# A change to a kernel

A Trainium2 kernel in raw Bass. Each change is traced through the code before it is run; then its result is given, and at the end why.

## The inputs

From the reference program:

~~~python
kernel_name = 'mk_gnn_preln_d1_gnn_r32_e59da9'
_drawn_inputs = setup_inputs
def setup_inputs(seed: int=0):
    np.random.seed(seed)
    _w = jnp.asarray
    def _rec_inputs():
        import jax
        import jax.numpy as jnp
        _gk = jax.random.key(seed)
        x = -0.0003713 + 1 * jax.random.normal(jax.random.fold_in(_gk, 1), (50000, 128), jnp.float32)
        src = jax.random.randint(jax.random.fold_in(_gk, 2), (25000,), 0, 50000, jnp.int32)
        dst = jax.random.randint(jax.random.fold_in(_gk, 3), (25000,), 0, 50000, jnp.int32)
        _o = jnp.argsort(dst, stable=True)
        src = src[_o]
        dst = dst[_o]
        edge_type_64 = jax.random.randint(jax.random.fold_in(_gk, 12), (25000,), 0, 64, jnp.int32)
        return (x, src, dst, edge_type_64)
    x, src, dst, edge_type_64 = _rec_inputs()
    def _L0_gnn_setup():
        import jax, jax.numpy as jnp
        import numpy as np
        N_HOPS = 3
        N_ENTITIES = 3125
        EMB = 128
        N_EDGES = 18750
        N_REL = 64
        key = jax.random.key(seed)
        k1, k2, k3, k4, k5, k6 = jax.random.split(key, 6)
        entity_emb = jax.random.normal(k1, (N_ENTITIES, EMB), dtype=jnp.float32)
        edge_emb = jax.random.normal(k2, (N_REL, EMB), dtype=jnp.float32)
        q_w = jax.random.normal(k3, (EMB, EMB), dtype=jnp.float32) * (1.0 / np.sqrt(EMB))
        k_w = jax.random.normal(k4, (EMB, EMB), dtype=jnp.float32) * (1.0 / np.sqrt(EMB))
        edge_index = jax.random.randint(k5, (2, N_EDGES), 0, N_ENTITIES, dtype=jnp.int64)
        edge_type = jax.random.randint(k6, (N_EDGES,), 0, N_REL, dtype=jnp.int64)
        return {'entity_emb': entity_emb, 'edge_emb': edge_emb, 'q_w': q_w, 'k_w': k_w, 'edge_index': edge_index, 'edge_type': edge_type, 'mess_dropout': 0}
    _L0_gnn_all = _L0_gnn_setup()
    _L0_gnn_in = {k: v for k, v in _L0_gnn_all.items() if k in ('edge_emb', 'q_w', 'k_w')}
    del _L0_gnn_all
    return {'x': x, 'src': src, 'dst': dst, 'edge_type_64': edge_type_64, 'L0_gnn_edge_emb': _L0_gnn_in['edge_emb'], 'L0_gnn_q_w': _L0_gnn_in['q_w'], 'L0_gnn_k_w': _L0_gnn_in['k_w']}
def setup_inputs(seed=0):
    import zlib
    import numpy as np
    out = dict(_drawn_inputs(seed))
    spreads = {}
    factors = {}
    for name, (base, spread) in spreads.items():
        noise = np.random.default_rng([zlib.crc32(name.encode()), seed]).standard_normal(out[name].shape)
        drawn = base * np.exp(spread * noise) if base else spread * noise
        out[name] = jnp.asarray(drawn.astype(out[name].dtype))
    for name, factor in factors.items():
        out[name] = (out[name] * factor).astype(out[name].dtype)
    return out
~~~

## The kernel

This version passes the check below. Parts that the changes do not touch are left out, as marked.

~~~python
from contextlib import ExitStack
import concourse.bass as bass
from concourse import mybir
F32 = mybir.dt.float32
I32 = mybir.dt.int32
U8 = mybir.dt.uint8
BF16 = mybir.dt.bfloat16
ALU = mybir.AluOpType
ACT = mybir.ActivationFunctionType
# ... lines 10 to 15 stand in the diff
Q = NT // 2
GT = 4
NG = NT // GT
NP = NG // 2
TS = 5
RS = 4
GH = NG // 2
NB = 5
LAG = NB + 1
DE = 16
NDE = 13
XE = 3
EROWS = P * DE
SC = 256
# ... lines 30 to 37 stand in the diff
EPS = 1e-5
PADKEY = 65536.0
NOSEG = 200.0
NTYPES_PAD = 64.0
LN_SUM, LN_DIF, LN_Q, LN_A, LN_Y, LN_RS, LN_NB = range(7)
# ... lines 43 to 50 left out
CARRY_AT = [SOFT_AT[h] + (h > 0) + -(-Q // PARTS[h]) + 1 for h in range(HOPS)]
# ... lines 52 to 54 left out
def sums_at(h, s):
    n = s - CARRY_AT[h]
    if n < 0 or s >= STEPS[h] - 1:
# ... lines 58 to 63 stand in the diff
def sums_before(h):
    return range(sums_first(h), min(sums_first(h) + 5, GH))
def sums_left(h):
    return range(sums_before(h).stop, GH)
def parts_left(h, j):
    left = sums_left(h)
    each = -(-Q // len(left))
    n = j - left.start
    return range(n * each, min((n + 1) * each, Q))
def gnn_kernel(nc, x, src, dst, etype, edge_emb, q_w, k_w, out):
    ctx = ExitStack()
    with ctx:
        def sb(name, shape, dt=F32):
            return ctx.enter_context(nc.sbuf_tensor(name, shape, dt))
        def sem(name):
            return ctx.enter_context(nc.semaphore(name))
        def dram(name, shape, dt=F32):
# ... lines 81 to 96 stand in the diff
        thT = sb("thT", [P, 2 * GT, D])
        wr = sb("wr", [P, 2 * GT, D])
        ohT = sb("ohT", [P, 2, GT * P])
        typ = sb("typ", [P, 2, GT * P], U8)
        junk = sb("junk", [P, GT, D], BF16)
        sqj = sb("sqj", [P, GT, D], BF16)
        ident = sb("ident", [P, P])
# ... lines 104 to 109 left out
        stats = sb("stats", [P, 4 * GT + DE, 6])
        lns = [sb(f"lns{u}", [P, 7, 4 * GT + DE]) for u in range(2)]
        dstats = stats[:, 0:DC, :]
        dlns = lns[0][:, :, 0:DC]
        minus1 = sb("minus1", [1, 1])
        onesr = sb("onesr", [1, P])
        gf = sb("gf", [Q, 2, R], BF16)
# ... lines 117 to 124 stand in the diff
        G_, WGF, WGB, GN, GNEG, WGFN, WGBN, GNNEG = range(8)
        lcol = sb("lcol", [P, NT])
        hidx = sb("hidx", [P, NT], I32)
        tidx = sb("tidx", [P, NT], I32)
        lidx = sb("lidx", [P, NT], I32)
        mfl = sb("mfl", [P, 2, NT], BF16)
        invc = sb("invc", [P, NT])
# ... lines 132 to 134 left out
        wcol = sb("wcol", [P, NT])
        wfl = sb("wfl", [P, Q, 2])
        bcg = sb("bcg", [P, 3, NT], BF16)
        ssq = sb("ssq", [P, 2, NB * GT])
        nwt = sb("nwt", [P, 4, NB * GT])
        nsc = sb("nsc", [P, NB * GT])
# ... lines 141 to 146 left out
        fxr = sb("fxr", [Q, 2, D])
# ... lines 148 to 155 left out
        flat = rt[:, :, :].rearrange("p n f -> p (n f)")
# ... lines 157 to 173 left out
        LH, LT, LS, LL, LF, LB, LSP = range(7)
        lx = [early(4 + k, P) for k in range(7)]
# ... lines 176 to 184 stand in the diff
        one_in = [hr[:, (2 + w) * GT:(3 + w) * GT, :] for w in range(2)]
        two_in = [hd[:, w * GT:(w + 1) * GT, :] for w in range(2)]
        ps = [ctx.enter_context(nc.psum_tensor(f"ps{i}", [P, GT, D], F32)) for i in range(8)]
        def bank(k):
            return ps[k][:, :, :].rearrange("p n f -> p (n f)")
        B_TR, B_KW, B_Z, B_REL, B_T, B_S = 0, 1, 2, 4, 5, 7
        S_LIN, S_ROW, S_CAR, S_W, S_FIX, S_COL = 0, 128, 328, 332, 200, 456
        def row(k):
            return bank(B_S)[0:1, S_ROW + k * Q:S_ROW + (k + 1) * Q]
        def col(k, n=P):
            return bank(B_S)[0:n, S_COL + k:S_COL + k + 1]
        s_ld = sem("s_ld")
# ... lines 197 to 202 stand in the diff
        s_dve = sem("s_dve")
        s_srt = sem("s_srt")
        s_xp = sem("s_xp")
        s_go = sem("s_go")
        s_idx = sem("s_idx")
        s_wr = sem("s_wr")
        s_rd = sem("s_rd")
        s_bc = sem("s_bc")
        s_seg = sem("s_seg")
        s_segp = sem("s_segp")
# ... lines 213 to 217 left out
        s_cy = [sem(f"s_cy{b}") for b in range(2)]
        s_t = [sem(f"s_t{r}") for r in range(TS)]
# ... lines 220 to 225 left out
        s_rs = [sem(f"s_rs{r}") for r in range(RS)]
        s_rl = [sem(f"s_rl{r}") for r in range(RS)]
        s_ac = sem("s_ac")
        s_as = [sem(f"s_as{r}") for r in range(TS)]
        s_lc = [sem(f"s_lc{r}") for r in range(TS)]
        s_rt = sem("s_rt")
# ... lines 232 to 239 left out
        s_sq = sem("s_sq")
        s_nr = sem("s_nr")
        s_ag = sem("s_ag")
        s_cs = sem("s_cs")
        s_fl = [sem(f"s_fl{r}") for r in range(2)]
        s_sc = [sem(f"s_sc{r}") for r in range(RS)]
        s_xd = [sem(f"s_xd{u}") for u in range(2)]
        s_od = [sem(f"s_od{u}") for u in range(2)]
# ... lines 248 to 253 stand in the diff
        s_de = sem("s_de")
        s_pace = sem("s_pace")
        block = ctx.enter_context(nc.Block())
# ... lines 257 to 263 stand in the diff
            return g // n + 1
        def slot_total(r, n):
            return len(range(r, NG, n))
        def t_value(h, g):
            r = g % TS
            if h == 0:
                return 2 * GT * 16 * uses(g, TS)
            return (2 + h - 1) * GT * 16 * slot_total(r, TS) + GT * 16 * uses(g, TS)
        dense_at = {}
# ... lines 273 to 282 stand in the diff
            return a[r0:r0 + DROWS, :].rearrange("(p j) f -> p j f", p=P)
        def early_rows(a, c):
            return a[c * EROWS:(c + 1) * EROWS, :].rearrange("(p j) f -> p j f", p=P)
        @block.sync
        def _(sp):
            sp.wait_ge(s_zero, 1)
            for t, a in zip(raws, (src, dst, etype)):
                sp.dma_start(t[0:Q, 0:2 * R], a[0:E].rearrange("(p c) -> p c", c=2 * R)).then_inc(s_ld, 16)
# ... lines 291 to 293 left out
            sp.wait_ge(s_go, 1)
            sp.dma_start(hs_d[0:1].rearrange("(a b) -> a b", a=1), minus1[:, :]).then_inc(s_wr, 16)
            sp.dma_start(hs_d[1:32769].rearrange("(p c) -> p c", c=SC), kbuf[0]).then_inc(s_wr, 16)
            sp.dma_start(vs_d.rearrange("(p c) -> p c", c=SC), vbuf).then_inc(s_wr, 16)
            sp.wait_ge(s_wr, 48)
            hs_v = bass.AP(tensor=hs_d.tensor, offset=0, ap=[[R, Q], [R * Q, 2], [1, R + 2]])
# ... lines 300 to 308 stand in the diff
                    sp.wait_ge(s_oh, g - 1)
                sp.dma_start(typ[0:NREL, g % 2, :],
                             typ_d[g * GT * P:(g + 1) * GT * P].rearrange("(a b) -> a b", a=1).broadcast_to([NREL, GT * P])
# ... lines 312 to 314 left out
            def load_early(c):
                if c < NDE:
                    if c >= XE:
                        sp.wait_ge(s_oe[c % XE], 16 * (c // XE))
                    sp.dma_start(xe[c % XE], early_rows(x, c)).then_inc(s_xe[c % XE], 16)
# ... lines 320 to 328 stand in the diff
                if c >= 2:
                    sp.wait_ge(s_od[c % 2], 16 * (c // 2))
                sp.dma_start(xd[c % 2], dense_rows(x, c)).then_inc(s_xd[c % 2], 16)
            def store_out(c):
                sp.wait_ge(s_do, c + 1)
                if c == ND - 1:
                    sp.wait_ge(s_od[(c - 1) % 2], 16 * ((c - 1) // 2 + 1))
                sp.dma_start(dense_rows(out, c), xd[c % 2]).then_inc(s_od[c % 2], 16)
            def dense(what, h, s, back):
                if (what, h, s - back) in dense_at:
                    store_out(dense_at[what, h, s - back])
                if (what, h, s) in dense_at:
                    load_x(dense_at[what, h, s] + 1)
# ... lines 342 to 357 stand in the diff
                        load_last(j - LAG + 2)
                else:
                    if j >= LAG:
                        store_agg(h, j - LAG)
                    dense("sums", h, j, 1)
            for h in range(HOPS):
                if h > 0:
                    sp.wait_ge(s_cs, 16 * NG * h)
                    def load_rel(g):
                        if g < NG:
                            if g >= RS:
                                sp.wait_ge(s_rt, h * NG + g - RS + 1)
                            sp.dma_start(flat2(ring(relr, g, RS)), rel_d[g]).then_inc(s_rl[g % RS], 16)
                    def load_agg(g):
# ... lines 372 to 378 stand in the diff
                    load_rel(2)
                    load_rel(3)
                for s in range(STEPS[h]):
                    if h == 0:
                        load_early(s + 1)
                        if s + 1 < NU:
                            for g in UNITS[s + 1]:
                                load_types(g)
# ... lines 387 to 393 stand in the diff
                            for g in UNITS[s]:
                                sp.wait_ge(s_rele, g + 1)
                                sp.dma_start(rel_d[g], flat2(ring(relr, g, RS))).then_inc(s_rs[g % RS], 16)
                    else:
                        load_agg(s + 2)
                        load_rel(s + 4)
                        dense("edges", h, s, 2)
# ... lines 401 to 406 left out
                if h == 0:
                    for r in range(RS):
                        sp.wait_ge(s_rs[r], 16 * slot_total(r, RS))
                    for r in range(TS):
                        sp.wait_ge(s_as[r], 16 * slot_total(r, TS))
# ... lines 412 to 416 left out
                for j in range(GH, NG):
                    sums(h, j)
                if h < HOPS - 1:
                    for g in range(NG - LAG, NG):
                        store_agg(h, g)
                else:
# ... lines 423 to 429 stand in the diff
                sp.wait_ge(s_oe[u], 16 * len(range(u, NDE, XE)))
        @block.gpsimd
        def _(pool):
            G = nc.gpsimd
            def pool_wait(sem_, value):
                pool.wait_ge(sem_, value)
                pool.sem_inc(s_pace, 1)
            G.memset(ident[:, :], 1.0).then_inc(s_const, 1)
            G.iota(pcol[:, :], pattern=[[0, 1]], base=0, channel_multiplier=1,
                   allow_small_or_imprecise_dtypes=True).then_inc(s_const, 1)
            pool.wait_ge(s_const, 2)
            G.affine_select(ident[:, :], ident[:, :], pattern=[[1, P]], base=0, channel_multiplier=-1,
                            compare_op=ALU.is_equal, fill=0.0).then_inc(s_const, 1)
            for k in range(1, 8):
# ... lines 444 to 487 stand in the diff
            class Chain:
                at = 0
                def note(self, ins):
                    self.at = self.at + 1
                    ins.then_inc(s_dve, 1)
                def join(self):
                    dve.wait_ge(s_dve, self.at)
                def __call__(self, ins):
                    self.note(ins)
                    self.join()
            ch = Chain()
            ch.note(V.memset(raws[0], int(PADKEY)))
            ch.note(V.memset(raws[1], 0))
            ch(V.memset(raws[2], 0))
# ... lines 502 to 509 stand in the diff
                    ch.note(ins)
                    done = ch.at
                    if between:
                        between.pop(0)()
                    dve.wait_ge(s_dve, done)
# ... lines 515 to 540 left out
            def dense_out(c):
                dve.wait_ge(s_dh, c + 1)
                V.scalar_tensor_tensor(flat2(xd[c % 2]), flat2(hd), 3.0, flat2(xd[c % 2]), ALU.mult, ALU.add).then_inc(s_do, 1)
# ... lines 544 to 583 left out
            for k in range(1, LOGN + 1):
                apply_sign(kbuf[at], k - 1)
                apply_sign(kbuf[at], k)
                if k > 8:
                    dve.sem_inc(s_srt, 1)
# ... lines 589 to 596 left out
                    dve.sem_inc(s_srt, 1)
# ... lines 598 to 605 left out
            dve.sem_inc(s_go, 1)
            segs = [0]
            def to_pe():
                dve.sem_inc(s_seg, 1)
                segs[0] += 1
                dve.wait_ge(s_segp, segs[0])
# ... lines 612 to 626 left out
            dve.sem_inc(s_idx, 1)
            ch(V.tensor_scalar(vi, vi, NREL - 1, None, ALU.bitwise_and))
            ch(V.tensor_copy(ty8[:, :, 0:R], vi))
            dve.sem_inc(s_go, 1)
# ... lines 631 to 636 left out
            ch.note(V.tensor_scalar(seg0, gf[:, :, :], -1.0, 1.0, ALU.mult, ALU.add))
            ch(V.memset(seg0f, 1.0))
# ... lines 639 to 649 stand in the diff
            ch.note(V.memset(gf[:, :, 0:1], 0.0))
            ch(V.memset(gb[:, :, R - 1:R], 0.0))
            ch.note(V.tensor_scalar(gfn[:, :, :], gf[:, :, :], BIG, -BIG, ALU.mult, ALU.add))
            ch(V.tensor_scalar(gbn[:, :, :], gb[:, :, :], BIG, -BIG, ALU.mult, ALU.add))
            to_pe()
            flags = bank(4)[0:1, :]
            ch.note(V.tensor_copy(keyc[:, :], col(0, Q)))
# ... lines 657 to 712 left out
            def softmax(h, b):
                dve.wait_ge(s_att, h * NG + (b + 1) * GH)
# ... lines 715 to 740 left out
                V.tensor_tensor(wfl[:, :, 1], wcol[:, half], mfl[:, 1, half], ALU.mult).then_inc(s_wf, 1)
            def carries(h, b):
# ... lines 743 to 757 left out
                if b == 0 and h > 0:
                    dve.wait_ge(s_cy[1], 32 * h)
                if b == 1:
                    dve.wait_ge(s_cy[0], 32 * (h + 1))
                V.tensor_copy(fxr[:, :, :].rearrange("p k f -> p (k f)"), bank(B_S)[0:Q, S_FIX:S_FIX + 2 * D]).then_inc(s_fix, 1)
            def weights(h, j):
                if h == 0 and j == 0:
                    dve.wait_ge(s_bc, 16)
                if j >= 2:
# ... lines 767 to 800 stand in the diff
                    if (j - LAG) % NB == 0:
                        norms(h, (j - LAG) // NB)
                    scale(h, j - LAG)
                dense("sums", h, j, 1)
            def early_out(c):
                dve.wait_ge(s_he, c + 1)
                V.scalar_tensor_tensor(flat2(xe[c % XE]), flat2(he), 3.0, flat2(xe[c % XE]), ALU.mult, ALU.add).then_inc(s_de, 1)
# ... lines 808 to 812 left out
            def product(h, g):
                if h == 0:
                    if g == GH:
                        for u in range(XE):
                            dve.wait_ge(s_oe[u], 16 * len(range(u, NDE, XE)))
                    dve.wait_ge(s_rele, g + 1)
# ... lines 819 to 828 stand in the diff
                def score(t):
                    if t == 0:
# ... lines 831 to 833 left out
                        if h > 0:
                            dve.wait_ge(s_lc[g % TS], 16 * ((h - 1) * slot_total(g % TS, TS) + uses(g, TS)))
                    z = bank(B_Z + 2 * (g % 2) + t // 2)[:, (t % 2) * 2 * D:(t % 2) * 2 * D + D] if wide else ps[B_Z + g % 2][:, t, :]
# ... lines 837 to 843 stand in the diff
                return [lambda t=t: score(t) for t in range(GT)]
            for h in range(HOPS):
                for s in range(STEPS[h]):
                    if h == 0:
                        unit = UNITS[s] if s < NU else []
                        old = UNITS[s - 1] if 0 < s <= NU else []
                        older = UNITS[s - 2] if s > 1 else []
                        for i, g in enumerate(unit):
# ... lines 852 to 859 stand in the diff
                                ch.note(V.bn_stats(stats[:, 4 * GT + t, :], xe[s % XE][:, t, :]))
                        ch.join()
# ... lines 862 to 896 left out
                for j in range(NG - NB, NG):
                    scale(h, j)
                if h < HOPS - 1:
                    dve.wait_ge(s_ag, h * NG + GH + 1)
                    to_pe()
                    ch(V.tensor_copy(ucol[:, :], col(1)))
                    to_pe()
                    ch(V.tensor_copy(qwT[:, D:D + 1], col(2)))
# ... lines 905 to 912 stand in the diff
            A.copy(qwT[:, 0:D], ps[7][:, 0, :]).then_inc(s_qTs, 1)
            def relu_rows(ln, n0, src_, dst_, n):
                for t in range(n):
                    ins = A.activation(dst_[:, t, :], src_[:, t, :], ACT.Relu, bias=ln[:, LN_NB, n0 + t:n0 + t + 1],
                                       scale=ln[:, LN_RS, n0 + t:n0 + t + 1])
                return ins
            def turned(h, g):
# ... lines 920 to 922 left out
                A.copy(rtT[:, (g % 2) * GT:(g % 2 + 1) * GT, :], ps[B_TR][:, :, :]).then_inc(s_rtTs, 1)
            def tanh(h, g):
# ... lines 925 to 927 left out
                A.activation(thT[:, (g % 2) * GT:(g % 2 + 1) * GT, :], ps[B_KW][:, :, :], ACT.Tanh).then_inc(s_th, 1)
            def related(g):
                act.wait_ge(s_rel, g + 1)
                if g >= RS:
                    act.wait_ge(s_rs[g % RS], 16 * (g // RS))
                    act.wait_ge(s_rt, g - RS + 1)
                A.copy(ring(relr, g, RS), ps[B_REL][:, :, :]).then_inc(s_rele, 1)
# ... lines 935 to 942 left out
            def exps(h, b):
# ... lines 944 to 946 left out
                A.activation(seg_x[:, :], seg_x[:, :], ACT.Exp).then_inc(s_expd, 1)
            def sums(h, j):
                n0 = h * NG + j
                act.wait_ge(s_T, n0 + 1)
                if j >= 2 * NB and j % NB == 0:
                    act.wait_ge(s_ag, n0 - 2 * NB + 1)
                if n0 > 0:
                    act.wait_ge(s_sq, GT * n0)
# ... lines 955 to 965 stand in the diff
                        unit = UNITS[s] if s < NU else []
                        old = UNITS[s - 1] if 0 < s <= NU else []
# ... lines 968 to 974 left out
                        if unit:
# ... lines 976 to 978 left out
                            for i, g in enumerate(unit):
                                relu_rows(lns[s % 2], i * GT, ring(tr, g, TS), ring(tr, g, TS), GT)
                                ins = relu_rows(lns[s % 2], (2 + i) * GT, ring(xr, g, TS), ring(hr, g, RS), GT)
                            ins.then_inc(s_lh, 1)
                        if s < NDE:
                            if s > 0:
                                act.wait_ge(s_de, s)
                            relu_rows(lns[s % 2], 4 * GT, xe[s % XE], he, DE).then_inc(s_he, 1)
# ... lines 987 to 1002 left out
        def _(pe):
            T = nc.tensor
            pe.wait_ge(s_const, 3)
            pe.wait_ge(s_cl, 48)
            T.transpose(ps[7][:, 0, :], qw[:, :], ident[:, :]).then_inc(s_qT, 1)
            for i in range(NPH):
                for way, (kk, vv) in enumerate(((kbuf[0], vbuf), (kT[0], vT))):
                    pe.wait_ge(s_srt, 2 * i + way + 1)
                    for c in range(2):
                        T.transpose(ps[0][:, c, :], kk[:, c * P:(c + 1) * P], ident[:, :])
                        ins = T.transpose(ps[1][:, c, :], vv[:, c * P:(c + 1) * P], ident[:, :])
                    ins.then_inc(s_xp, 1)
# ... lines 1015 to 1018 left out
            def to_tiles(lin_, out_):
                for b in range(2):
                    ins = T.transpose(out_[:, b * Q:(b + 1) * Q], lin_[:, b, :], ident[0:Q, 0:Q])
# ... lines 1022 to 1025 left out
            to_tiles(lx[LH], bank(0)[:, 0:NT]).then_inc(s_segp, 1)
            asked()
            T.matmul(col(0, Q), onesr[:, 0:Q], hp[0:1, 1, 1:2], start=True, stop=True)
            for k in range(2):
                for b in range(2):
                    ins = T.transpose(bank(4)[0:1, k * NT + b * Q:k * NT + (b + 1) * Q], gcol[:, k, b:b + 1], ident[0:Q, 0:Q])
            ins.then_inc(s_segp, 1)
# ... lines 1033 to 1039 left out
            T.matmul(bank(6)[:, 0:NT], onesr[:, :], erow[:, G_, :], start=True, stop=True).then_inc(s_segp, 1)
            def whole_segments():
                asked()
                T.transpose(row(0), seg_f[:, R - 1:R], ident[0:Q, 0:Q])
                T.transpose(row(1), seg_b[:, 0:1], ident[0:Q, 0:Q]).then_inc(s_segp, 1)
                asked()
                for k in range(2):
                    ins = T.transpose(bank(B_S)[0:Q, S_CAR + k:S_CAR + k + 1], rcar[k][:, :], ident[0:1, 0:1])
                ins.then_inc(s_segp, 1)
            def to_columns():
                asked()
                T.transpose(bank(B_S)[:, S_W:S_W + Q], wlin[:, :], ident[0:Q, 0:Q]).then_inc(s_segp, 1)
            for b in range(2):
                whole_segments()
                to_columns()
            def turn(h, g):
                pe.wait_ge(s_rt, h * NG + g + 1)
# ... lines 1057 to 1063 stand in the diff
                if h * NG + g > 0:
                    pe.wait_ge(s_th, h * NG + g)
                T.matmul(bank(B_KW), kw[:, :], flat2(rtT[:, (g % 2) * GT:(g % 2 + 1) * GT, :]), start=True, stop=True).then_inc(s_rg, 1)
            def back(h, g):
                wide = h > 0 and g < GH
                pe.wait_ge(s_th, h * NG + g + 1)
                if g >= 2:
                    pe.wait_ge(s_att, h * NG + g - (0 if g == GH else 1))
                for t in range(GT):
                    th = thT[:, (g % 2) * GT + t, :]
                    if wide:
                        z = bank(B_Z + 2 * (g % 2) + t // 2)[:, (t % 2) * 2 * D:(t % 2) * 2 * D + D + 1]
                        ins = T.matmul(z, th, qwT[:, :], start=True, stop=True)
                    else:
                        ins = T.matmul(ps[B_Z + g % 2][:, t, :], th, qwT[:, 0:D], start=True, stop=True)
                ins.then_inc(s_zz, 1)
            def relations(g):
# ... lines 1081 to 1083 left out
                for t in range(GT):
                    ins = T.matmul(ps[B_REL][:, t, :], ohT[0:NREL, g % 2, t * P:(t + 1) * P], emb[:, :], start=True, stop=True)
                ins.then_inc(s_rel, 1)
            def softmax(b):
                asked()
                T.transpose(bank(B_S)[0:Q, S_LIN:S_LIN + P], att[:, b * Q:(b + 1) * Q], ident[:, :]).then_inc(s_segp, 1)
# ... lines 1090 to 1092 left out
            def parts(h, b, some):
                if not len(some):
                    return
                if some[0] == 0:
                    pe.wait_ge(s_wf, 2 * h + b + 1)
# ... lines 1098 to 1104 stand in the diff
                asked()
                for k in range(2):
                    ins = T.transpose(bank(B_S)[0:Q, S_FIX + k * D:S_FIX + (k + 1) * D], cT[:, k, :], ident[:, :])
                ins.then_inc(s_segp, 1)
            def sums(h, j):
                if j % GH == 0:
                    pe.wait_ge(s_cy[j // GH], 32 * (h + 1))
                pe.wait_ge(s_w, h * NG + j + 1)
# ... lines 1113 to 1119 stand in the diff
                    for j in sums_at(h, s - 1):
                        sums(h, j)
# ... lines 1122 to 1147 left out
                for j in sums_left(h):
                    parts(h, 1, parts_left(h, j))
                    sums(h, j)
                carries()
                for j in range(GH, NG):
# ... lines 1153 to 1159 stand in the diff
def kernel(**inputs):
    import numpy as _np
# ... lines 1162 to 1174 left out
~~~

## The check

Each version is built for the chip and then run in the instruction-level simulator with its race detector on. The run must end, and the outputs must be finite and agree with the reference within bounds. A version can fail by a data race, a semaphore race, a deadlock, NaN or inf, wrong values, a read of memory that it has not written, or a refusal by the build. The simulator fills memory that was never written with NaN and refuses most reads of bytes that still belong to an earlier tile.

## Change 1, to the kernel above

~~~diff
--- before.py
+++ after.py
@@ -10,6 +10,7 @@
 N, E, D, NREL = 50000, 25000, 128, 64
 HOPS = 3
 R = 125
+DP = 129
 NT = E // R
 P = 128
 NS = NT * P
@@ -30,8 +31,8 @@
 LOGN = 15
 DC = 8
 DROWS = P * DC
-ZC = 1000
-NZ = N * D // (P * ZC)
+ZP, ZC = 80, 5375
+NZ = N * DP // (ZP * ZC)
 ND = -(-(N - NDE * EROWS) // DROWS)
 BIG = 2.0e38
 LOWEST = -1.0e38
@@ -58,6 +59,8 @@
         return range(0)
     if h == 0:
         return range(min(2 * n, GH), min(2 * n + 2, GH))
+    if h == 1:
+        return range(min(n, GH), min(n + 1, GH))
     return range(n // 2, n // 2 + 1) if n % 2 == 1 else range(0)
 def sums_first(h):
     return sum(len(sums_at(h, s)) for s in range(STEPS[h]))
@@ -81,16 +84,16 @@
             return nc.dram_tensor(name, shape, dt, kind="Internal").ap()
         hs_d = dram("hs_d", [32768 + 128])
         vs_d = dram("vs_d", [32768])
-        lid_d = dram("lid_d", [NS], U8)
+        lid_d = dram("lid_d", [E], U8)
         typ_d = dram("typ_d", [NS], U8)
-        ntab_d = dram("ntab_d", [N, D])
+        ntab_d = dram("ntab_d", [N, DP])
         rel_d = dram("rel_d", [NG, P, GT * D])
-        acc_d = dram("acc_d", [NG, P, GT * D])
-        agg_d = [dram(f"agg{k}_d", [NG, P, GT * D]) for k in range(HOPS - 1)]
-        rt = sb("rt", [P, NT, D])
-        segbc = sb("segbc", [P, NT, P], U8)
-        tr = sb("tr", [P, TS * GT, D])
-        xr = sb("xr", [P, TS * GT, D])
+        acc_d = dram("acc_d", [NG, P, GT * DP])
+        agg_d = [dram(f"agg{k}_d", [GT + NS, DP]) for k in range(HOPS - 1)]
+        rt = sb("rt", [P, NT, DP])
+        segbc = sb("segbc", [P, NT, R], U8)
+        tr = sb("tr", [P, TS * GT, DP])
+        xr = sb("xr", [P, TS * GT, DP])
         relr = sb("relr", [P, RS * GT, D])
         hr = sb("hr", [P, RS * GT, D])
         rtT = sb("rtT", [P, 2 * GT, D])
@@ -117,8 +120,6 @@
         gb = sb("gb", [Q, 2, R], BF16)
         gfn = sb("gfn", [Q, 2, R], BF16)
         gbn = sb("gbn", [Q, 2, R], BF16)
-        lid8 = sb("lid8", [Q, 2, P], U8)
-        ty8 = sb("ty8", [Q, 2, P], U8)
         gcol = sb("gcol", [Q, 2, 2])
         keyc = sb("keyc", [Q, 1])
         rows = sb("rows", [1, 8, NT], BF16)
@@ -176,9 +177,12 @@
         seg0, seg0f, seg0n = (early(11 + k, R) for k in range(3))
         erow = flat[0:1, 40 * SC:40 * SC + 5 * NT].rearrange("p (k n) -> p k n", k=5)
         whrow = erow[:, 4, :]
-        xe = [rt[:, Q + w * DE:Q + (w + 1) * DE, :] for w in range(XE)]
-        he = rt[:, Q + XE * DE:Q + (XE + 1) * DE, :]
-        zeros = thT[:, :, :].rearrange("p n f -> p (n f)")[:, 0:ZC]
+        lid8 = flat[0:Q, 47 * SC:47 * SC + 64].bitcast(U8)[:, 0:2 * R].rearrange("p (b r) -> p b r", b=2)
+        ty8 = flat[0:Q, 48 * SC:48 * SC + 64].bitcast(U8).rearrange("p (b r) -> p b r", b=2)
+        upper = flat[:, Q * DP:NT * DP]
+        xe = [upper[:, w * DE * D:(w + 1) * DE * D].rearrange("p (n f) -> p n f", f=D) for w in range(XE)]
+        he = upper[:, XE * DE * D:(XE + 1) * DE * D].rearrange("p (n f) -> p n f", f=D)
+        zeros = upper[0:ZP, 0:ZC]
         xd = [hr[:, w * DC:(w + 1) * DC, :] for w in range(2)]
         hd = ohT[:, :, :].rearrange("p u (t f) -> p (u t) f", f=D)
         base_in = [hr[:, w * GT:(w + 1) * GT, :] for w in range(2)]
@@ -197,6 +201,7 @@
         s_cl = sem("s_cl")
         s_const = sem("s_const")
         s_zero = sem("s_zero")
+        s_zm = sem("s_zm")
         s_z = sem("s_z")
         s_qT = sem("s_qT")
         s_qTs = sem("s_qTs")
@@ -248,6 +253,7 @@
         s_dln = sem("s_dln")
         s_dh = sem("s_dh")
         s_do = sem("s_do")
+        s_num = sem("s_num")
         s_xe = [sem(f"s_xe{u}") for u in range(XE)]
         s_oe = [sem(f"s_oe{u}") for u in range(XE)]
         s_he = sem("s_he")
@@ -257,7 +263,13 @@
         def tiles(g):
             return slice(g * GT, (g + 1) * GT)
         def ring(buf, g, n):
-            return buf[:, (g % n) * GT:(g % n + 1) * GT, :]
+            return buf[:, (g % n) * GT:(g % n + 1) * GT, 0:D]
+        def ring_rows(buf, g, n):
+            return flat2(buf[:, (g % n) * GT:(g % n + 1) * GT, :])
+        def edge_rows(g):
+            return rt[:, g * GT:(g + 1) * GT, 0:D]
+        def slot_rows(table, g):
+            return table[GT + g * GT * P:GT + (g + 1) * GT * P, :].rearrange("(p i) f -> p (i f)", p=P)
         def flat2(ap):
             return ap.rearrange("p n f -> p (n f)")
         def uses(g, n):
@@ -273,10 +285,9 @@
         chunks = iter(range(ND))
         for k in range(8):
             dense_at["sums", 0, GH + 3 * k] = next(chunks)
-        for k in range(7):
-            dense_at["edges", 1, 3 * k] = next(chunks)
-        for k in range(8):
-            dense_at["sums", 1, GH + 3 * k] = next(chunks)
+        for h, n in ((1, 7), (2, 8)):
+            for k in range(n):
+                dense_at["edges", h, 3 * k] = next(chunks)
         assert next(chunks, None) is None
         def dense_rows(a, c):
             r0 = min(NDE * EROWS + c * DROWS, N - DROWS)
@@ -300,9 +311,9 @@
             sp.dma_start(hp, hs_v).then_inc(s_rd, 16)
             sp.dma_start(vl, vs_d[0:E].rearrange("(b q r) -> q b r", b=2, r=R)).then_inc(s_rd, 16)
             sp.wait_ge(s_go, 2)
-            sp.dma_start(typ_d.rearrange("(b q r) -> q b r", b=2, r=P), ty8[:, :, :]).then_inc(s_wr, 16)
+            sp.dma_start(typ_d.rearrange("(b q r) -> q b r", b=2, r=P), ty8).then_inc(s_wr, 16)
             sp.wait_ge(s_go, 3)
-            sp.dma_start(lid_d.rearrange("(b q r) -> q b r", b=2, r=P), lid8[:, :, :]).then_inc(s_wr, 16)
+            sp.dma_start(lid_d.rearrange("(b q r) -> q b r", b=2, r=R), lid8).then_inc(s_wr, 16)
             sp.wait_ge(s_wr, 80)
             def load_types(g):
                 if g >= 2:
@@ -320,9 +331,10 @@
             def store_early(c):
                 sp.wait_ge(s_de, c + 1)
                 sp.dma_start(early_rows(out, c), xe[c % XE]).then_inc(s_oe[c % XE], 16)
+            sp.wait_ge(s_z, 16 * (NZ + 1))
             load_early(0)
             sp.dma_start(segbc[:, :, :].rearrange("p n f -> p (n f)"),
-                         lid_d[:].rearrange("(a b) -> a b", a=1).broadcast_to([P, NS])).then_inc(s_bc, 16)
+                         lid_d[:].rearrange("(a b) -> a b", a=1).broadcast_to([P, E])).then_inc(s_bc, 16)
             def load_x(c):
                 if c >= ND:
                     return
@@ -342,16 +354,20 @@
             def carries(h, b):
                 sp.wait_ge(s_fix, 2 * h + b + 1)
                 for k in range(2):
-                    sp.dma_start(rt[R + k:R + k + 1, b * Q:(b + 1) * Q, :], fxr[:, k, :]).then_inc(s_cy[b], 16)
+                    sp.dma_start(rt[R + k:R + k + 1, b * Q:(b + 1) * Q, 0:D], fxr[:, k, :]).then_inc(s_cy[b], 16)
             def load_last(g):
                 if g >= 2:
                     sp.wait_ge(s_ag, (HOPS - 1) * NG + g - 1)
-                sp.dma_start(flat2(base_in[g % 2]), acc_d[g]).then_inc(s_fl[g % 2], 16)
-                sp.dma_start(flat2(one_in[g % 2]), agg_d[0][g]).then_inc(s_fl[g % 2], 16)
-                sp.dma_start(flat2(two_in[g % 2]), agg_d[1][g]).then_inc(s_fl[g % 2], 16)
+                def rows_of(a):
+                    return a.rearrange("p (i f) -> p i f", f=DP)[:, :, 0:D]
+                sp.dma_start(base_in[g % 2], rows_of(acc_d[g])).then_inc(s_fl[g % 2], 16)
+                sp.dma_start(one_in[g % 2], rows_of(slot_rows(agg_d[0], g))).then_inc(s_fl[g % 2], 16)
+                sp.dma_start(two_in[g % 2], rows_of(slot_rows(agg_d[1], g))).then_inc(s_fl[g % 2], 16)
             def store_agg(h, g):
                 sp.wait_ge(s_ag, h * NG + g + 1)
-                sp.dma_start(agg_d[h][g], flat2(rt[:, tiles(g), :])).then_inc(s_cs, 16)
+                if h == 0 and g % GH == 0:
+                    sp.wait_ge(s_num, g // GH + 1)
+                sp.dma_start(slot_rows(agg_d[h], g), flat2(rt[:, tiles(g), :])).then_inc(s_cs, 16)
             def sums(h, j):
                 if h == HOPS - 1:
                     if j >= LAG - 2:
@@ -372,7 +388,7 @@
                         if g < NG:
                             if g >= TS:
                                 sp.wait_ge(s_att, h * NG + g - TS + 1)
-                            sp.dma_start(flat2(ring(xr, g, TS)), agg_d[h - 1][g]).then_inc(s_lc[g % TS], 16)
+                            sp.dma_start(ring_rows(xr, g, TS), slot_rows(agg_d[h - 1], g)).then_inc(s_lc[g % TS], 16)
                     for g in range(2):
                         load_rel(g)
                         load_agg(g)
@@ -387,7 +403,7 @@
                         if 0 < s <= NU:
                             for g in UNITS[s - 1]:
                                 sp.wait_ge(s_ac, g + 1)
-                                sp.dma_start(acc_d[g], flat2(ring(xr, g, TS))).then_inc(s_as[g % TS], 16)
+                                sp.dma_start(acc_d[g], ring_rows(xr, g, TS)).then_inc(s_as[g % TS], 16)
                         if 0 < s <= NDE:
                             store_early(s - 1)
                         if s < NU:
@@ -423,7 +439,7 @@
                     for g in range(NG - LAG + 2, NG):
                         load_last(g)
             for r in range(RS):
-                sp.wait_ge(s_sc[r], HOPS * 16 * GT * slot_total(r, RS))
+                sp.wait_ge(s_sc[r], 2 * 16 * GT * slot_total(r, RS))
             for u in range(2):
                 sp.wait_ge(s_od[u], 16 * len(range(u, ND, 2)))
             for u in range(XE):
@@ -444,44 +460,59 @@
                 G.iota(sgn[k], pattern=[[0, SC >> (k + 1)], [-2, 2], [0, 1 << k]], base=1, channel_multiplier=0,
                        allow_small_or_imprecise_dtypes=True).then_inc(s_const, 1)
             G.iota(pbits[:, 8:9], pattern=[[0, 1]], base=0, channel_multiplier=1).then_inc(s_const, 1)
-            def fetch(buf, g, t, table, idx, done):
-                G.indirect_dma_start(out=buf[:, (g % TS) * GT + t, :], out_offset=None, in_=table[:, :],
-                                     in_offset=bass.IndirectOffsetOnAxis(ap=idx[:, g * GT + t:g * GT + t + 1], axis=0)
-                                     ).then_inc(done, 16)
+            G.memset(zeros, 0.0).then_inc(s_zm, 1)
+            def fetch(row, n, table, idx, done):
+                G.indirect_dma_start(out=row, out_offset=None, in_=table[:, :],
+                                     in_offset=bass.IndirectOffsetOnAxis(ap=idx[:, n:n + 1], axis=0)).then_inc(done, 16)
+            def number(b):
+                G.iota(rt[:, b * Q:(b + 1) * Q, D:D + 1].rearrange("p (g i) f -> p g (i f)", i=GT), pattern=[[GT * P, GH], [1, GT]],
+                       base=GT + b * GH * GT * P, channel_multiplier=GT, allow_small_or_imprecise_dtypes=True).then_inc(s_num, 1)
+            def scatter(h, g, table, width):
+                pool_wait(s_ag, h * NG + g + 1)
+                for t in range(GT):
+                    n = g * GT + t
+                    G.indirect_dma_start(out=table[:, :], out_offset=bass.IndirectOffsetOnAxis(ap=lidx[:, n:n + 1], axis=0),
+                                         in_=rt[:, n, 0:width], in_offset=None, bounds_check=N - 1,
+                                         oob_is_err=False).then_inc(s_sc[g % RS], 16)
             pool_wait(s_idx, 1)
             for g in range(NG):
                 if g >= TS:
                     pool_wait(s_rt, g - TS + 1)
                     pool_wait(s_as[g % TS], 16 * (g // TS))
                 for t in range(GT):
-                    fetch(tr, g, t, x, tidx, s_t[g % TS])
-                    fetch(xr, g, t, x, hidx, s_t[g % TS])
-            pool_wait(s_z, 16 * NZ)
-            for h in range(HOPS):
-                c0 = h * NG
-                if h > 0:
-                    for r in range(RS):
-                        pool_wait(s_sc[r], 16 * GT * slot_total(r, RS) * h)
-                    for g in range(NG):
-                        if g >= TS:
-                            pool_wait(s_rt, c0 + g - TS + 1)
-                        for t in range(GT):
-                            fetch(tr, g, t, ntab_d, tidx, s_t[g % TS])
-                    if h < HOPS - 1:
-                        for g in range(NG - TS, NG):
-                            pool_wait(s_t[g % TS], t_value(h, g))
-                if h == HOPS - 1:
-                    for u in range(2):
-                        pool_wait(s_od[u], 16 * len(range(u, ND, 2)))
-                    for u in range(XE):
-                        pool_wait(s_oe[u], 16 * len(range(u, NDE, XE)))
-                for g in range(NG):
-                    pool_wait(s_ag, c0 + g + 1)
-                    for t in range(GT):
-                        G.indirect_dma_start(out=(out if h == HOPS - 1 else ntab_d)[:, :],
-                                             out_offset=bass.IndirectOffsetOnAxis(ap=lidx[:, g * GT + t:g * GT + t + 1], axis=0),
-                                             in_=rt[:, g * GT + t, :], in_offset=None, bounds_check=N - 1,
-                                             oob_is_err=False).then_inc(s_sc[g % RS], 16)
+                    k = (g % TS) * GT + t
+                    fetch(tr[:, k, 0:D], g * GT + t, x, tidx, s_t[g % TS])
+                    fetch(xr[:, k, 0:D], g * GT + t, x, hidx, s_t[g % TS])
+                if g == GH + TS:
+                    number(0)
+            pool_wait(s_z, 16 * (NZ + 1))
+            pool_wait(s_num, 1)
+            for g in range(NG):
+                if g == 8:
+                    pool_wait(s_rt, NG)
+                    number(1)
+                if g == GH:
+                    pool_wait(s_num, 2)
+                scatter(0, g, ntab_d, DP)
+            for r in range(RS):
+                pool_wait(s_sc[r], 16 * GT * slot_total(r, RS))
+            for g in range(NG):
+                if g >= TS:
+                    pool_wait(s_rt, NG + g - TS + 1)
+                for t in range(GT):
+                    fetch(tr[:, (g % TS) * GT + t, :], g * GT + t, ntab_d, tidx, s_t[g % TS])
+            pool_wait(s_cs, 2 * 16 * NG)
+            for g in range(NG):
+                if g >= TS:
+                    pool_wait(s_rt, 2 * NG + g - TS + 1)
+                for t in range(GT):
+                    fetch(tr[:, (g % TS) * GT + t, :], g * GT + t, agg_d[1], tidx, s_t[g % TS])
+            for u in range(2):
+                pool_wait(s_od[u], 16 * len(range(u, ND, 2)))
+            for u in range(XE):
+                pool_wait(s_oe[u], 16 * len(range(u, NDE, XE)))
+            for g in range(NG):
+                scatter(2, g, out, D)
         @block.vector
         def _(dve):
             V = nc.vector
@@ -502,8 +533,8 @@
             dve.sem_inc(s_zero, 1)
             ch.note(V.memset(minus1[:, :], -1.0))
             ch.note(V.memset(onesr[:, :], 1.0))
-            ch(V.memset(zeros, 0.0))
-            dve.sem_inc(s_zero, 1)
+            ch.note(V.memset(xr[:, :, D:D + 1], 0.0))
+            ch.join()
             def layer_norm(st, ln, n, s_out, between=()):
                 between = list(between)
                 def step(ins):
@@ -639,11 +670,11 @@
             ch.note(V.memset(seg0[:, :, 0:1], 0.0))
             ch(V.memset(seg0f[:, :, 0:1], 0.0))
             ch(V.tensor_tensor_scan(seg0n.rearrange(fl2), seg0f.rearrange(fl2), seg0.rearrange(fl2), 0.0, ALU.mult, ALU.add))
+            V.tensor_copy(lid8, seg0n).then_inc(s_go, 1)
             ch.note(V.tensor_copy(lx[LS][:, :, 0:R], seg0n))
             ch.note(V.memset(lx[LS][:, :, R:R + 1], 0.0))
             ch.note(V.tensor_copy(lx[LS][:, :, R + 1:R + 2], seg0n[:, :, R - 1:R]))
             ch(V.memset(lx[LS][:, :, R + 2:P], NOSEG))
-            V.tensor_copy(lid8[:, :, :], lx[LS]).then_inc(s_go, 1)
             ch.note(V.scalar_tensor_tensor(lx[LL][:, :, 0:R], gb[:, :, :], PADKEY, cur, ALU.mult, ALU.add))
             ch.note(V.tensor_tensor(lx[LF][:, :, 0:R], cur, first.to_broadcast([Q, 2, R]), ALU.is_equal))
             ch(V.tensor_tensor(lx[LB][:, :, 0:R], cur, last_.to_broadcast([Q, 2, R]), ALU.is_equal))
@@ -767,34 +798,34 @@
                     dve.wait_ge(s_T, h * NG + j - 1)
                 for t in range(GT):
                     n = j * GT + t
-                    ins = V.tensor_scalar(wr[:, (j % 2) * GT + t, :], segbc[:, n, :], lcol[:, n:n + 1], wcol[:, n:n + 1],
+                    ins = V.tensor_scalar(wr[:, (j % 2) * GT + t, 0:R], segbc[:, n, :], lcol[:, n:n + 1], wcol[:, n:n + 1],
                                           ALU.is_equal, ALU.mult)
                 ins.then_inc(s_w, 1)
             def norms(h, i):
                 dve.wait_ge(s_nr, h * NG + NB * (i + 1))
-                v, y, a, z = (nwt[:, k, :] for k in range(4))
-                ch(V.tensor_scalar(v, ssq[:, i % 2, :], 1e-30, None, ALU.max))
+                v, y, a, z = (nwt[0:R, k, :] for k in range(4))
+                ch(V.tensor_scalar(v, ssq[0:R, i % 2, :], 1e-30, None, ALU.max))
                 ch(V.tensor_scalar(y.bitcast(I32), v.bitcast(I32), -0.5, RSQRT_BITS, ALU.mult, ALU.add))
                 for k in range(3):
                     ch(V.scalar_tensor_tensor(a, y, -0.5, y, ALU.mult, ALU.mult))
                     ch(V.tensor_tensor(a, a, v, ALU.mult))
                     ch(V.scalar_tensor_tensor(z, a, 1.5, y, ALU.add, ALU.mult))
                     y, z = z, y
-                ch(V.scalar_tensor_tensor(nsc[:, :], y, 1e12, invc[:, i * NB * GT:(i + 1) * NB * GT], ALU.min, ALU.mult))
+                ch(V.scalar_tensor_tensor(nsc[0:R, :], y, 1e12, invc[0:R, i * NB * GT:(i + 1) * NB * GT], ALU.min, ALU.mult))
             def scale(h, j):
                 u = j % NB
                 if h < HOPS - 1:
-                    V.tensor_tensor(rt[:, tiles(j), :], rt[:, tiles(j), :],
-                                    nsc[:, u * GT:(u + 1) * GT].unsqueeze(2).to_broadcast([P, GT, D]), ALU.mult).then_inc(s_ag, 1)
+                    V.tensor_tensor(edge_rows(j)[0:R], edge_rows(j)[0:R],
+                                    nsc[0:R, u * GT:(u + 1) * GT].unsqueeze(2).to_broadcast([R, GT, D]), ALU.mult).then_inc(s_ag, 1)
                     return
                 dve.wait_ge(s_fl[j % 2], 48 * (j // 2 + 1))
                 for t in range(GT):
                     n = j * GT + t
-                    ch.note(V.scalar_tensor_tensor(rt[:, n, :], rt[:, n, :], nsc[:, u * GT + t:u * GT + t + 1], base_in[j % 2][:, t, :],
-                                                   ALU.mult, ALU.add))
+                    ch.note(V.scalar_tensor_tensor(rt[0:R, n, 0:D], rt[0:R, n, 0:D], nsc[0:R, u * GT + t:u * GT + t + 1],
+                                                   base_in[j % 2][0:R, t, :], ALU.mult, ALU.add))
                 ch.join()
-                ch(V.tensor_tensor(rt[:, tiles(j), :], rt[:, tiles(j), :], one_in[j % 2], ALU.add))
-                V.tensor_tensor(rt[:, tiles(j), :], rt[:, tiles(j), :], two_in[j % 2], ALU.add).then_inc(s_ag, 1)
+                ch(V.tensor_tensor(edge_rows(j)[0:R], edge_rows(j)[0:R], one_in[j % 2][0:R], ALU.add))
+                V.tensor_tensor(edge_rows(j)[0:R], edge_rows(j)[0:R], two_in[j % 2][0:R], ALU.add).then_inc(s_ag, 1)
             def sums(h, j):
                 weights(h, j)
                 if j >= LAG:
@@ -819,10 +850,11 @@
                 else:
                     dve.wait_ge(s_t[g % TS], t_value(h, g))
                     dve.wait_ge(s_rl[g % RS], 16 * ((h - 1) * slot_total(g % RS, RS) + uses(g, RS)))
-                V.tensor_tensor(rt[:, tiles(g), :], ring(tr, g, TS), ring(relr, g, RS), ALU.mult).then_inc(s_rt, 1)
+                if h == 1:
+                    V.tensor_copy(tidx[:, tiles(g)], tr[:, (g % TS) * GT:(g % TS + 1) * GT, D])
+                V.tensor_tensor(edge_rows(g), ring(tr, g, TS), ring(relr, g, RS), ALU.mult).then_inc(s_rt, 1)
             def base_rows(g):
-                V.scalar_tensor_tensor(flat2(ring(xr, g, TS)), flat2(ring(hr, g, RS)), 3.0, flat2(ring(xr, g, TS)),
-                                       ALU.mult, ALU.add).then_inc(s_ac, 1)
+                V.scalar_tensor_tensor(ring(xr, g, TS), ring(hr, g, RS), 3.0, ring(xr, g, TS), ALU.mult, ALU.add).then_inc(s_ac, 1)
             def scores(h, g):
                 left, n = (hr, RS) if h == 0 else (xr, TS)
                 wide = h > 0 and g < GH
@@ -837,7 +869,7 @@
                     if wide and t % 2 == 0:
                         V.tensor_copy(att2[:, g * GT + t:g * GT + t + 2],
                                       bank(B_Z + 2 * (g % 2) + t // 2).rearrange("p (n f) -> p n f", n=2)[:, :, D])
-                    ins = V.scalar_tensor_tensor(junk[:, t, :], z, 1.0, left[:, (g % n) * GT + t, :],
+                    ins = V.scalar_tensor_tensor(junk[:, t, :], z, 1.0, left[:, (g % n) * GT + t, 0:D],
                                                  ALU.mult, ALU.mult, accum_out=att[:, g * GT + t:g * GT + t + 1])
                     if t == GT - 1:
                         ins.then_inc(s_att, 1)
@@ -852,8 +884,8 @@
                             dve.wait_ge(s_t[g % TS], t_value(0, g))
                             for t in range(GT):
                                 j = (g % TS) * GT + t
-                                ch.note(V.bn_stats(stats[:, i * GT + t, :], tr[:, j, :]))
-                                ch.note(V.bn_stats(stats[:, (2 + i) * GT + t, :], xr[:, j, :]))
+                                ch.note(V.bn_stats(stats[:, i * GT + t, :], tr[:, j, 0:D]))
+                                ch.note(V.bn_stats(stats[:, (2 + i) * GT + t, :], xr[:, j, 0:D]))
                         if s < NDE:
                             dve.wait_ge(s_xe[s % XE], 16 * (s // XE + 1))
                             for t in range(DE):
@@ -905,8 +937,9 @@
         @block.scalar
         def _(act):
             A = nc.scalar
-            act.wait_ge(s_zero, 2)
-            zt = ntab_d.rearrange("n f -> (n f)").rearrange("(z p c) -> z p c", p=P, c=ZC)
+            act.wait_ge(s_zm, 1)
+            act.dma_start(agg_d[1][0:GT, :], zeros[0:GT, 0:DP]).then_inc(s_z, 16)
+            zt = ntab_d.rearrange("n f -> (n f)").rearrange("(z p c) -> z p c", p=ZP, c=ZC)
             for z in range(NZ):
                 act.dma_start(zt[z], zeros).then_inc(s_z, 16)
             act.wait_ge(s_qT, 1)
@@ -955,11 +988,10 @@
                 for t in range(GT):
                     n = j * GT + t
                     k = (j % NB) * GT + t
-                    A.activation(sqj[:, t, :], ps[B_T + j % 2][:, t, :], ACT.Square, scale=invc[:, n:n + 1],
-                                 accum_out=ssq[:, j // NB % 2, k:k + 1]).then_inc(s_sq, 1)
-                A.copy(rt[:, tiles(j), :], ps[B_T + j % 2][:, :, :]).then_inc(s_nr, 1)
+                    A.activation(sqj[0:R, t, :], ps[B_T + j % 2][0:R, t, :], ACT.Square, scale=invc[0:R, n:n + 1],
+                                 accum_out=ssq[0:R, j // NB % 2, k:k + 1]).then_inc(s_sq, 1)
+                A.copy(edge_rows(j)[0:R], ps[B_T + j % 2][0:R, :, :]).then_inc(s_nr, 1)
                 dense_in("sums", h, j)
-            act.wait_ge(s_z, 16 * NZ)
             for h in range(HOPS):
                 for s in range(STEPS[h]):
                     if h == 0:
@@ -1057,7 +1089,7 @@
                 if h * NG + g > 0:
                     pe.wait_ge(s_rtTs, h * NG + g)
                 for t in range(GT):
-                    ins = T.transpose(ps[B_TR][:, t, :], rt[:, g * GT + t, :], ident[:, :])
+                    ins = T.transpose(ps[B_TR][:, t, :], rt[:, g * GT + t, 0:D], ident[:, :])
                 ins.then_inc(s_rtT, 1)
             def keys(h, g):
                 pe.wait_ge(s_rtTs, h * NG + g + 1)
@@ -1098,7 +1130,7 @@
                     if b == 1:
                         T.matmul(col(0), onesr[:, :], cell[:, C_G:C_G + 1], start=True, stop=True)
                 for n in some:
-                    ins = T.matmul(bank(B_S)[:, 2 * n:2 * n + 2], rt[:, b * Q + n, :], wfl[:, n, :], start=True, stop=True)
+                    ins = T.matmul(bank(B_S)[:, 2 * n:2 * n + 2], rt[:, b * Q + n, 0:D], wfl[:, n, :], start=True, stop=True)
                 if some[-1] == Q - 1:
                     ins.then_inc(s_part, 1)
             def carries():
@@ -1113,7 +1145,7 @@
                 if h * NG + j >= 2:
                     pe.wait_ge(s_nr, h * NG + j - 1)
                 for t in range(GT):
-                    ins = T.matmul(ps[B_T + j % 2][:, t, :], wr[:, (j % 2) * GT + t, :], rt[:, j * GT + t, :], start=True, stop=True)
+                    ins = T.matmul(ps[B_T + j % 2][0:R, t, :], wr[:, (j % 2) * GT + t, 0:R], rt[:, j * GT + t, 0:D], start=True, stop=True)
                 ins.then_inc(s_T, 1)
             for h in range(HOPS):
                 for s in range(STEPS[h]):
@@ -1153,7 +1185,7 @@
                     sums(h, j)
                 if h < HOPS - 1:
                     asked()
-                    T.matmul(col(1), rt[:, Q, :], ident[:, 0:1], start=True, stop=True).then_inc(s_segp, 1)
+                    T.matmul(col(1), rt[:, Q, 0:D], ident[:, 0:1], start=True, stop=True).then_inc(s_segp, 1)
                     asked()
                     T.matmul(col(2), qw[:, :], ucol[:, :], start=True, stop=True).then_inc(s_segp, 1)
 _INS = ['x', 'src', 'dst', 'edge_type_64', 'L0_gnn_edge_emb', 'L0_gnn_q_w', 'L0_gnn_k_w']
~~~

### Trace

1. Hunks in order.
- Constants: `DP = 129`; `ZP, ZC = 80, 5375`; `NZ` recomputed.
- `sums_at` gains an h == 1 case.
- `lid_d` becomes [E]; `ntab_d`, `acc_d` and `agg_d` widen to 129 columns, with `agg_d` as a flat table of GT+NS rows.
- `rt`, `tr`, `xr` gain column 128. `segbc` narrows to R. `lid8`, `ty8`, `zeros`, `xe`, `he` become views of `flat`.
- New `s_zm`, `s_num`; helpers `ring_rows`, `edge_rows`, `slot_rows`.
- `dense_at` moves its last 8 chunks to the edge steps of hop 2.
- SP: new `s_z` wait, strided `carries` and `load_last`, `store_agg` waits on `s_num`.
- Pool: memset of `zeros`, `number`, hop-1 scatter removed, hop-2 gather from `agg_d[1]`.
- DVE: memset of a column of `xr`, `lid8` from `seg0n`, 0:R work, `tidx` rewritten in hop 1.
- ACT: zeroing rearranged, one `s_z` wait removed. PE: 0:R outputs, 0:D reads.

2. Zeroing. 50000·129 = 6,450,000 and 80·5375 = 430,000, so NZ = 15 exactly. `zeros` covers `upper` elements 0..5374 of 12,900 on partitions 0..79. Pool writes it and increments `s_zm`; ACT waits 1. ACT issues one write of `agg_d[1][0:GT]` plus 15, so `s_z` ends at 256 = 16·(NZ+1). Does a load of `xe`, which shares these bytes, run too soon? SP has `sp.wait_ge(s_z, 16 * (NZ + 1))` before `load_early(0)`. The old ACT wait protected `thT`, which no longer holds zeros, so its removal leaves nothing open. Only ACT waited for `s_zero` at 2; it now waits on `s_zm`, and SP needs just 1.

3. Overlays in `flat`. `upper` starts at 100·129 = 12900. `lid8` takes 12032..12095 and `ty8` 12288..12351, below it; `erow` ends at 10240+1000 = 11240. Four blocks of 2048 need 8192 elements of `upper`, which fits. The sort buffers' places and the padding write of `ty8` stand in omitted lines, so overlap with them cannot be read off. `lid8` is stored before `sp.wait_ge(s_wr, 80)`. That wait precedes the `xe` loads on which DVE depends, so the products come later than that read.

4. Space. `rt` +800 bytes per partition, `segbc` −600, `tr` and `xr` +80 each, `lid8` and `ty8` −512 together. The sum is −152.

5. Numbering. `number(b)` writes GT + b·25·512 + 512·g + 4·p + i. `slot_rows` puts tile i, partition p of group g at row GT + 512·g + 4·p + i. First slot 4, last 4+49·512+511 = 25603, and the table has 25604 rows. These are exact in fp32. `number(0)` runs at g = 30 after `pool_wait(s_rt, 26)`, when groups 0..25 have been written and the lower half's early views are finished on DVE. `number(1)` comes after `s_rt` 50, when `xe` is drained. The column is disjoint from all 0:D writes. Do its readers wait? Scatter waits `s_num` 1 and, at g = GH, 2; `store_agg` waits the same at g = 0 and 25. Pool's wait for `s_rt` 50 at scatter group 8 needs from Pool only work that it has already issued, so no cycle arises.

6. Index route. Hop 1 gathers 129 columns of `ntab_d`. An untouched node has 0.0 in column 128, which selects row 0 of `agg_d[1]`, zeroed by ACT. `product` copies `tr[..., D]` into `tidx` before the multiply that increments `s_rt`. Group g's gather has already consumed `tidx` for g, since DVE waited on `s_t`. Hop 2 starts after `pool_wait(s_cs, 2 * 16 * NG)` = 1600, exactly all stores of two hops; the last of those stores follow all hop-1 products, so `tidx` and the `tr` slots are free.

7. Semaphores of the scatter. `s_sc` now counts hop 0 and hop 2: the final wait `2 * 16 * GT * slot_total` agrees. `t_value` still gives 2 fetches per tile in hop 0 and one in each later hop, matching the new loops.

8. Rows 125..127. `sums` now writes PSUM partitions 0:125 and every reader uses 0:R. `rt` rows 125..127 keep products and carries, which are finite. They go into `agg_d` and `xr`, where they affect only scores of padding rows; the last additions use 0:R. The scatter still covers all 128 partitions through unchanged `lidx`, whose construction is omitted. The contraction still spans 128 partitions of `wr`, all written by `weights` in columns 0:R.

9. `acc_d` stores 129 columns of `xr`. Who writes column 128? `V.memset(xr[:, :, D:D + 1], 0.0)`, ordered on DVE before `s_ac`. Fetches touch 0:D only, so it survives until `load_agg` overwrites it after the `s_as` waits.

10. `sums_at` for h = 1 gives one group per step. Could `sums_left` be empty, dropping `parts(1, 1)`? That needs 20 or more groups inside the steps; STEPS and SOFT_AT are omitted. Sums start only after the first half's softmax and its parts, over half way through the edge steps, so about 25 steps minus the part steps remain. The pace is lower than hop 0's two per step. The wide Z banks 2..5 belong to g < GH, earlier than the B_T banks 5 and 6.

11. Dense chunks. ND = ceil(23376/1024) = 23 = 8+7+8. The last, 22, starts at step 21 of hop 2 and its store is issued at step 23. `xd` shares `hr` with `base_in` and `one_in`. Does `load_last(0)` overwrite chunk 22 while it is being stored? The printed `load_last` has no `s_od` wait, and SP issue order is not completion order: the Trainium skill says DMAs of one queue are not mutually ordered. The first `load_last` is at sums j = 4, n = 9 for h = 2, past step 35. If a wait guards this alias, it may be in the omitted lines 401 to 406 or 412 to 416. If it stands ahead of step 23 with a full count it would hang; if it stands by the sums it holds. This remains open, the weakest point.

12. Views. `fetch` rows are contiguous runs of 128 or 129 fp32. `ring` is now strided for `tr` and `xr`; `base_rows` dropped `flat2`, while `relr` stays contiguous. `number` folds a size-1 axis, which does not change addressing. Pool touches only SBUF and DRAM here.

13. Product overwrites. Hop-1 products follow `s_cs` 800 through the SP's relation loads; hop-2 products follow `s_cs` 1600 through the gathers. Output scatters follow full `s_od` and `s_oe`.

14. Weighing: no printed line yields a certain failure. The riskiest new access is the hop-2 gather through rewritten `tidx`, closed by `pool_wait(s_cs, 2 * 16 * NG)`. The `xd` alias and the omitted overlay lines hold the remaining risk, with a race as the likelier form. The forecast is a pass.

Verdict before the run: it passes the check (chance of passing: 70 in 100).

### Result

The version passed the check. It also gave the right result on a Trainium2 chip.

## Why change 1 passed

A near version failed with a semaphore race:

~~~text
SemaphoreRace: SP (I-53) waits for semaphore $103 s_zero >= 1, which can be met by Pool (I-1343) (incremented it to 1) and also by DVE (I-5542) (incremented it to 2): on hardware the wait may pass after either.
~~~

From that version to this one:

~~~diff
--- before.py
+++ after.py
@@ -202,4 +202,5 @@
         s_const = sem("s_const")
         s_zero = sem("s_zero")
+        s_zm = sem("s_zm")
         s_z = sem("s_z")
         s_qT = sem("s_qT")
@@ -365,4 +366,6 @@
             def store_agg(h, g):
                 sp.wait_ge(s_ag, h * NG + g + 1)
+                if h == 0 and g % GH == 0:
+                    sp.wait_ge(s_num, g // GH + 1)
                 sp.dma_start(slot_rows(agg_d[h], g), flat2(rt[:, tiles(g), :])).then_inc(s_cs, 16)
             def sums(h, j):
@@ -458,5 +461,5 @@
                        allow_small_or_imprecise_dtypes=True).then_inc(s_const, 1)
             G.iota(pbits[:, 8:9], pattern=[[0, 1]], base=0, channel_multiplier=1).then_inc(s_const, 1)
-            G.memset(zeros, 0.0).then_inc(s_zero, 1)
+            G.memset(zeros, 0.0).then_inc(s_zm, 1)
             def fetch(row, n, table, idx, done):
                 G.indirect_dma_start(out=row, out_offset=None, in_=table[:, :],
@@ -486,7 +489,8 @@
             pool_wait(s_num, 1)
             for g in range(NG):
-                if g == GH:
+                if g == 8:
                     pool_wait(s_rt, NG)
                     number(1)
+                if g == GH:
                     pool_wait(s_num, 2)
                 scatter(0, g, ntab_d, DP)
@@ -934,5 +938,5 @@
         def _(act):
             A = nc.scalar
-            act.wait_ge(s_zero, 2)
+            act.wait_ge(s_zm, 1)
             act.dma_start(agg_d[1][0:GT, :], zeros[0:GT, 0:DP]).then_inc(s_z, 16)
             zt = ntab_d.rearrange("n f -> (n f)").rearrange("(z p c) -> z p c", p=ZP, c=ZC)
~~~

The easiest place to break is the gate on the first loads. SP runs `sp.wait_ge(s_zero, 1)` and then loads `src`, `dst` and `etype` into `raws`. DVE fills the same buffers first, `V.memset(raws[0], int(PADKEY))` among them, and then issues `dve.sem_inc(s_zero, 1)`. The value 1 must therefore mean that DVE's fills are done.

Before the change both printed increments of `s_zero` were DVE's, so the first could only be the one after the fills. The change moves the clearing of `zeros` to Pool. Pool's completion says nothing about `raws`.

The near version let Pool signal with `G.memset(zeros, 0.0).then_inc(s_zero, 1)`. The message names the pair: SP (I-53) could pass on Pool (I-1343) or on DVE (I-5542). Passing on Pool's, the loads could land before DVE's fills and be overwritten; that consequence was not run.

Here the memset increments `s_zm`, ACT waits `act.wait_ge(s_zm, 1)`, and DVE's second increment is gone. One printed increment is left on `s_zero`, and SP's wait has one meaning.

The deciding rule comes from the message: a wait must not be one that increments of different engines can meet, where the increment it does not count is ordered neither after the wait nor after the increments it counts. The Trainium skill's architecture page supports it, since engines run in parallel and meet only through semaphores.

The trace in hindsight. Step 2 decided the matter, noting that ACT "now waits on `s_zm`, and SP needs just 1". It counted the waits without asking which engine's increment can supply that 1, so the risk shown by the near version was closed only in part. Step 14 ranked the `tidx` gather as riskiest instead. The figures recount: 15 zeroing writes, `s_z` 256, last slot 25603, 23 chunks and −152 bytes. Steps 3, 8, 10 and 11 leaned on omitted lines, and "past step 35" in step 11 was a guess. The pass settles, for the simulator's schedule and its race detector, the `xd` alias of step 11, the overlay doubt of step 3 and the empty `sums_left` of step 10; the chip run adds only a right result.

To carry over. When an initialisation moves to another engine, list every increment of the semaphore it signals and check that each existing wait can still be met only by the event it stands for; a low threshold such as 1 is met by whichever engine arrives first.
